# Two-layer compressed interaction network with an MLP head over gathered embeddings

A Trainium2 kernel in raw Bass, and a series of changes to it. Each change is traced through the code, then its result is given.

Pool gathers 32 embedding fields for tiles of 128 batch rows into `emb`; SP writes them to `fields_dram` and loads rotated copies back for 64 blocks of 16 rows. For each block Vector makes two layer-0 and eight layer-1 products in a ring of four `prod` slots, and the Tensor engine accumulates them into `out0` and `out1`. Five layer-1 steps are split: Scalar rounds the product into `zh`, Pool or Vector writes the remainder into `zl`, and three matmul terms replace one. Scalar also applies the ReLUs and replicates the hidden rows into `hrep`, and Vector sums over the embedding dimension into `feat0` and `feat1`, which feed a three-layer MLP at the end. All order between engines comes from counting semaphores such as `prod_made`, `prod_used`, `split_rounded` and `left_used`.

## The inputs

The reference program's inputs, by name, type and shape:

~~~text
dense_ctx: float32 [1024, 16]
ids: int32 [1024, 32]
tbl_0: float32 [125000, 64]
tbl_1: float32 [125000, 64]
tbl_2: float32 [125000, 64]
tbl_3: float32 [1250, 64]
tbl_4: float32 [1000, 64]
tbl_5: float32 [1000, 64]
tbl_6: float32 [12500, 64]
tbl_7: float32 [12500, 64]
tbl_8: float32 [1000, 64]
tbl_9: float32 [12500, 64]
tbl_10: float32 [1000, 64]
tbl_11: float32 [1250, 64]
tbl_12: float32 [12500, 64]
tbl_13: float32 [1250, 64]
tbl_14: float32 [1000, 64]
tbl_15: float32 [1250, 64]
tbl_16: float32 [1000, 64]
tbl_17: float32 [12500, 64]
tbl_18: float32 [12500, 64]
tbl_19: float32 [12500, 64]
tbl_20: float32 [12500, 64]
tbl_21: float32 [1250, 64]
tbl_22: float32 [1000, 64]
tbl_23: float32 [1000, 64]
tbl_24: float32 [1250, 64]
tbl_25: float32 [1000, 64]
tbl_26: float32 [1250, 64]
tbl_27: float32 [1000, 64]
tbl_28: float32 [1250, 64]
tbl_29: float32 [1250, 64]
tbl_30: float32 [1000, 64]
tbl_31: float32 [1000, 64]
W_top1: float32 [208, 512]
b_top1: float32 [512]
W_top2: float32 [512, 256]
b_top2: float32 [256]
W_top3: float32 [256, 1]
L0_rec_W0: float32 [128, 1024]
L0_rec_b0: float32 [128]
L0_rec_W1: float32 [128, 2048]
L0_rec_b1: float32 [128]
~~~

## The kernel

This version passes the check below.

~~~python
import numpy as np
import concourse.bass as bass
from concourse import mybir
from contextlib import ExitStack
F32 = mybir.dt.float32
I32 = mybir.dt.int32
ALU = mybir.AluOpType
ACT = mybir.ActivationFunctionType
AX = mybir.AxisListType
P = 128
BATCH, FIELDS, DIM, DENSE = 1024, 32, 64, 16
OUT = 128
HID = OUT // 2
QUADS = P // FIELDS
ROWS = 16
COLS = ROWS * DIM
BLOCKS = BATCH // ROWS
BANK = 512
HALVES = COLS // BANK
ROTS = FIELDS // QUADS
L0_FULL = ROTS // 2
LOW = ROTS // 2
LEFT = FIELDS // 2
HBLKS = HID // FIELDS
PAIR = 2
HALF = ROTS // PAIR
L0_STEPS = LOW // PAIR
L1_STEPS = HBLKS * HALF
STEPS = L0_STEPS + L1_STEPS
RING = 4
SPLIT = (0, 2, 4, 5, 7)
POOL_SPLIT = (0, 2, 4, 7)
DVE_SPLIT = 5
PARTS = 3
NS, NPS = len(SPLIT), len(POOL_SPLIT)
L1_ORDER = (1, 3, 0, 2, 6, 4, 5, 7)
F32R = mybir.dt.float32r
GROUP = 4
GROUPS = FIELDS // GROUP
AHEAD = 3
TILES = BATCH // P
TILE_BLOCKS = P // ROWS
assert GROUPS == TILE_BLOCKS and HBLKS == HALVES == PAIR
PITCH = BATCH * DIM + 1024
H1, H2 = 512, 256
C1, C2 = H1 // P, H2 // P
MN = BATCH // BANK
def l0_base(n):
    return L0_STEPS + (n - 1) * STEPS
def l1_base(n):
    return n * STEPS + 2 * L0_STEPS
def l1_used(n, k):
    return l1_base(n) + L1_ORDER.index(k) + 1
def is_past(n, m):
    return not isinstance(n, int) or n > m
def is_first(n):
    return not is_past(n, 0)
LAST = BLOCKS - 1
LAST_BASE = l1_base(LAST) - L0_STEPS
L1_SLOT = [l1_base(b) % RING for b in range(2)]
assert 2 * STEPS % RING == 0
def cin_mlp(nc, ids, dense_t, w0_first, w0_second, w0l_first, w0l_second, w1, b0, b1, w_top1, b_top1, w_top2, b_top2, w_top3,
            tables, y):
    ctx = ExitStack()
    with ctx:
        def sb(name, shape, dt=F32):
            return ctx.enter_context(nc.sbuf_tensor(name, shape, dt))
        def pb(name, shape):
            return ctx.enter_context(nc.psum_tensor(name, shape, F32))
        def sem(name):
            return ctx.enter_context(nc.semaphore(name))
        fields_dram = nc.dram_tensor("fields_dram", (2 * FIELDS, PITCH), F32).ap()
        idx_first = sb("idx_first", [P, FIELDS], I32)
        idx = [sb(f"idx{g}", [P, GROUP], I32) for g in range(GROUPS)]
        emb = sb("emb", [P, FIELDS, DIM])
        rot_low = [sb(f"rot_low{b}", [P, LOW, COLS]) for b in range(2)]
        rot_high = sb("rot_high", [P, ROTS - LOW, COLS])
        xrep = sb("xrep", [P, COLS])
        prod = [sb(f"prod{r}", [P, PAIR, COLS]) for r in range(RING)]
        relu = sb("relu", [P, 2, COLS])
        relu0, relu1 = relu[:, 0, :], relu[:, 1, :]
        zh = [sb(f"zh{u}", [P, PAIR, COLS], F32R) for u in range(PARTS)]
        zl = [sb(f"zl{u}", [P, PAIR, COLS], F32R) for u in range(PARTS)]
        left_x = sb("left_x", [P, BANK])
        left_y = sb("left_y", [P, BANK])
        left_z = sb("left_z", [P, BANK])
        left_parts = sb("left_parts", [P, BANK], F32R)
        w0_sb = sb("w0_sb", [P, LOW, OUT])
        w0b_sb = sb("w0b_sb", [P, LOW, OUT])
        w0l_sb = sb("w0l_sb", [P, HALVES, OUT])
        w0lb_sb = sb("w0lb_sb", [P, HALVES, OUT])
        w0l_parts = sb("w0l_parts", [P, HALVES, OUT], F32R)
        w1h = sb("w1h", [P, NS * PAIR, OUT], F32R)
        w1l = sb("w1l", [P, NS * PAIR, OUT], F32R)
        w1_sb = sb("w1_sb", [P, L1_STEPS * PAIR, OUT])
        b0_sb = sb("b0_sb", [P, 1])
        b1_sb = sb("b1_sb", [P, 1])
        wt1_sb = sb("wt1_sb", [P, 2, H1])
        bt1_sb = sb("bt1_sb", [P, C1])
        wt2_sb = sb("wt2_sb", [P, C1, H2])
        bt2_sb = sb("bt2_sb", [P, C2])
        wt3_sb = sb("wt3_sb", [P, C2])
        feat0 = sb("feat0", [P, BATCH])
        feat1 = sb("feat1", [P, BATCH])
        y_sb = sb("y_sb", [1, BATCH])
        h1_sb = [prod[c // PAIR][:, c % PAIR, :] for c in range(C1)]
        h2_sb = relu
        out0 = pb("out0", [P, COLS])
        out1 = pb("out1", [P, COLS])
        hrep = pb("hrep", [P, HBLKS, COLS])
        banks = [hrep[:, j // HALVES, (j % HALVES) * BANK:(j % HALVES + 1) * BANK] for j in range(4)] + \
                [out0[:, j * BANK:(j + 1) * BANK] for j in range(2)] + \
                [out1[:, j * BANK:(j + 1) * BANK] for j in range(2)]
        idx_first_loaded = sem("idx_first_loaded")
        idx_loaded = [sem(f"idx_loaded{g}") for g in range(GROUPS)]
        group_started = sem("group_started")
        gathered = [sem(f"gathered{g}") for g in range(GROUPS)]
        scratch_written = [sem(f"scratch_written{g}") for g in range(GROUPS)]
        xrep_loaded = sem("xrep_loaded")
        left_loaded = sem("left_loaded")
        rot_low_loaded = [[sem(f"rot_low_loaded{b}_{t}") for t in range(L0_STEPS)] for b in range(2)]
        rot_high_loaded = [sem(f"rot_high_loaded{t}") for t in range(L0_STEPS, HALF)]
        w0_loaded = sem("w0_loaded")
        w1_loaded = sem("w1_loaded")
        bias_loaded = sem("bias_loaded")
        top_loaded = sem("top_loaded")
        w0_folded = sem("w0_folded")
        w0l_rounded = sem("w0l_rounded")
        w0l_split = sem("w0l_split")
        w1_rounded = sem("w1_rounded")
        w1_split = sem("w1_split")
        zeroed = sem("zeroed")
        prod_made = sem("prod_made")
        prod_used = sem("prod_used")
        split_rounded = sem("split_rounded")
        pool_split_made = sem("pool_split_made")
        dve_split_made = sem("dve_split_made")
        left_made = sem("left_made")
        left_rounded = sem("left_rounded")
        left_split = sem("left_split")
        left_used = sem("left_used")
        relu0_made = sem("relu0_made")
        relu1_made = sem("relu1_made")
        hrep_made = sem("hrep_made")
        sum0_made = sem("sum0_made")
        sum1_made = sem("sum1_made")
        h1_done = sem("h1_done")
        h1_made = sem("h1_made")
        h2_done = sem("h2_done")
        h2_made = sem("h2_made")
        y_done = sem("y_done")
        y_made = sem("y_made")
        y_stored = sem("y_stored")
        block = ctx.enter_context(nc.Block())
        def split_made(n, k):
            if k == DVE_SPLIT:
                return dve_split_made, n + 1
            return pool_split_made, n * NPS + (POOL_SPLIT.index(k) + 1)
        def over_tiles(eng, period, end):
            full = TILES - 2
            with eng.Fori(0, full) as i:
                for v in range(TILE_BLOCKS):
                    period(i * TILE_BLOCKS + v, v, i + (1 + (v + AHEAD) // GROUPS))
            start = full * TILE_BLOCKS
            tail = start + TILE_BLOCKS - 1
            for n in range(start, tail):
                v = n % TILE_BLOCKS
                period(n, v, TILES - 1 if v + AHEAD < GROUPS else None)
            pairs = (end - tail) // 2
            with eng.Fori(0, pairs) as i:
                for u in range(2):
                    period(i * 2 + (tail + u), TILE_BLOCKS - 1 + u, None)
            for n in range(tail + 2 * pairs, end):
                period(n, n % TILE_BLOCKS, None)
        @block.gpsimd
        def _(pool):
            def gather(f, src, c):
                pool.indirect_dma_start(
                    out=emb[:, f, :], out_offset=None, in_=tables[f],
                    in_offset=bass.IndirectOffsetOnAxis(ap=src[:, c:c + 1], axis=0),
                ).then_inc(gathered[f // GROUP], 16)
            def load_idx(g, tile):
                pool.dma_start(idx[g][:, :], ids[bass.ds(tile * P, P), g * GROUP:(g + 1) * GROUP]
                               ).then_inc(idx_loaded[g], 16)
            def gather_group(g, tile):
                pool.wait_ge(idx_loaded[g], tile * 16)
                pool.sem_inc(group_started, 1)
                for c in range(GROUP):
                    gather(g * GROUP + c, idx[g], c)
            def split(n, k, slot):
                u = SPLIT.index(k)
                pool.wait_ge(split_rounded, n * NS + (u + 1))
                pool.tensor_tensor(zl[u % PARTS][:, :, :], prod[(slot + k) % RING][:, :, :],
                                   zh[u % PARTS][:, :, :].bitcast(F32), ALU.subtract).then_inc(pool_split_made, 1)
            def period(n, v, tile):
                slot = L1_SLOT[v % 2]
                if tile is not None:
                    g = (v + AHEAD) % GROUPS
                    gather_group(g, tile)
                    if not (isinstance(tile, int) and g == GROUPS - 1):
                        after, tile_after = (g + 1) % GROUPS, tile + (g + 1) // GROUPS
                        pool.wait_ge(scratch_written[after], tile_after * 32)
                        load_idx(after, tile_after)
                for k in POOL_SPLIT:
                    split(n, k, slot)
            pool.wait_ge(idx_first_loaded, 16)
            for f in range(FIELDS):
                gather(f, idx_first, f)
            for g in range(AHEAD + 1):
                load_idx(g, 1)
            for g in range(AHEAD):
                pool.wait_ge(scratch_written[g], 32)
                gather_group(g, 1)
            pool.wait_ge(scratch_written[AHEAD], 32)
            over_tiles(pool, period, LAST)
            for k in POOL_SPLIT:
                split(LAST, k, LAST_BASE)
        @block.sync
        def _(sp):
            def write_scratch(t, g):
                sp.wait_ge(gathered[g], (t + 1) * (16 * GROUP))
                for c in range(2):
                    row = c * FIELDS + g * GROUP
                    sp.dma_start(
                        fields_dram[row:row + GROUP, bass.ds(t * (P * DIM), P * DIM)].rearrange(
                            "f (p d) -> p f d", d=DIM),
                        emb[:, g * GROUP:(g + 1) * GROUP, :]).then_inc(scratch_written[g], 16)
            def scratch_ready(n):
                for g in range(GROUPS):
                    sp.wait_ge(scratch_written[g], n * (32 // TILE_BLOCKS) + 32)
            def load_rotations(n, t, tile, loaded):
                for q in range(QUADS):
                    row = t * PAIR * QUADS + q
                    rows = fields_dram[row:row + FIELDS, bass.ds(n * COLS, COLS)]
                    both = bass.AP(tensor=rows.tensor, offset=rows.offset,
                                   ap=[[PITCH, FIELDS], [QUADS * PITCH, PAIR], [1, COLS]])
                    sp.dma_start(tile[q * FIELDS:(q + 1) * FIELDS, :, :], both).then_inc(loaded, 16)
            def load_l0(n, b, new_tile=False):
                cols = bass.ds(n * COLS, COLS)
                if not is_first(n):
                    sp.wait_ge(left_made, n)
                if new_tile:
                    scratch_ready(n)
                for tile, row in ((left_x, 0), (left_y, LEFT)):
                    for q in range(QUADS):
                        sp.dma_start(tile[q * FIELDS:(q + 1) * FIELDS, :],
                                     fields_dram[row:row + LEFT, cols].rearrange("i (h c) -> h i c", h=HALVES)
                                     ).then_inc(left_loaded, 16)
                if not is_first(n):
                    sp.wait_ge(prod_made, l0_base(n - 1) + L0_STEPS if is_past(n, 1) else L0_STEPS)
                for q in range(QUADS):
                    sp.dma_start(xrep[q * FIELDS:(q + 1) * FIELDS, :], fields_dram[0:FIELDS, cols]
                                 ).then_inc(xrep_loaded, 16)
                for t in range(L0_STEPS):
                    if is_past(n, 1):
                        sp.wait_ge(prod_made, l1_base(n - 2) + (HALF + t + 1))
                    load_rotations(n, t, rot_low[b][:, t * PAIR:(t + 1) * PAIR, :], rot_low_loaded[b][t])
            def load_high(n):
                for t in range(L0_STEPS, HALF):
                    if not is_first(n):
                        sp.wait_ge(prod_made, l1_base(n - 1) + (HALF + t + 1))
                    at = (t - L0_STEPS) * PAIR
                    load_rotations(n, t, rot_high[:, at:at + PAIR, :], rot_high_loaded[t - L0_STEPS])
            def period(n, v, tile):
                load_l0(n + 2, v % 2, new_tile=v == TILE_BLOCKS - 2)
                load_high(n + 1)
                if tile is not None:
                    write_scratch(tile, (v + AHEAD) % GROUPS)
            sp.dma_start(idx_first[:, :], ids[0:P, :]).then_inc(idx_first_loaded, 16)
            for g in range(GROUPS):
                write_scratch(0, g)
            for n in range(2):
                load_l0(n, n, new_tile=n == 0)
            load_high(0)
            for g in range(AHEAD):
                write_scratch(1, g)
            over_tiles(sp, period, LAST - 1)
            load_high(LAST)
            sp.wait_ge(y_made, MN)
            sp.dma_start(y.rearrange("b o -> o b"), y_sb[0:1, :]).then_inc(y_stored, 16)
            sp.wait_ge(y_stored, 16)
        @block.scalar
        def _(act):
            act.dma_start(w0_sb[:, :, :], w0_first).then_inc(w0_loaded, 16)
            act.dma_start(w0b_sb[:, :, :], w0_second).then_inc(w0_loaded, 16)
            act.dma_start(w0l_sb[:, :, :], w0l_first).then_inc(w0_loaded, 16)
            act.dma_start(w0lb_sb[:, :, :], w0l_second).then_inc(w0_loaded, 16)
            act.dma_start(b0_sb[:, :], b0).then_inc(bias_loaded, 16)
            act.dma_start(b1_sb[:, :], b1).then_inc(bias_loaded, 16)
            act.dma_start(w1_sb[:, :, :], w1).then_inc(w1_loaded, 16)
            act.wait_ge(zeroed, 1)
            act.dma_start(feat0[0:DENSE, :], dense_t).then_inc(top_loaded, 16)
            act.dma_start(wt1_sb[:, :, :], w_top1).then_inc(top_loaded, 16)
            act.dma_start(bt1_sb[:, :], b_top1).then_inc(top_loaded, 16)
            act.dma_start(wt2_sb[:, :, :], w_top2).then_inc(top_loaded, 16)
            act.dma_start(bt2_sb[:, :], b_top2).then_inc(top_loaded, 16)
            act.dma_start(wt3_sb[:, :], w_top3).then_inc(top_loaded, 16)
            def finish_l0(n):
                act.wait_ge(left_used, n + 1)
                if not is_first(n):
                    act.wait_ge(sum0_made, n)
                act.activation(relu0[HID:P, :], out0[HID:P, :], ACT.Relu,
                               bias=b0_sb[HID:P, :]).then_inc(relu0_made, 1)
            def replicate_h(n, j):
                if j == 0:
                    act.wait_ge(left_used, n + 1)
                if not is_first(n):
                    act.wait_ge(prod_made, l1_base(n - 1) + (j + 1) * HALF)
                for q in range(QUADS):
                    h = slice(j * FIELDS, (j + 1) * FIELDS)
                    act.activation(hrep[q * FIELDS:(q + 1) * FIELDS, j, :], out0[h, :], ACT.Relu,
                                   bias=b0_sb[h, :]).then_inc(hrep_made, 1)
            def finish_l1(n, base=None):
                base = l1_base(n) if base is None else base
                act.wait_ge(prod_used, base + L1_STEPS)
                if not is_first(n):
                    act.wait_ge(sum1_made, n)
                act.activation(relu1[:, :], out1[:, :], ACT.Relu, bias=b1_sb[:, :]).then_inc(relu1_made, 1)
            def round_left(n):
                act.wait_ge(left_made, n + 1)
                if not is_first(n):
                    act.wait_ge(left_used, n)
                act.activation(left_parts[:, :], left_z[:, :], ACT.Copy).then_inc(left_rounded, 1)
            def round_split(n, k, slot, base=None):
                base = l1_base(n) if base is None else base
                u = SPLIT.index(k)
                act.wait_ge(prod_made, base + (k + 1))
                if u >= PARTS:
                    act.wait_ge(prod_used, base + (L1_ORDER.index(SPLIT[u - PARTS]) + 1))
                elif not is_first(n):
                    before = max(w for w in range(NS) if w % PARTS == u)
                    act.wait_ge(prod_used, l1_used(n - 1, SPLIT[before]))
                act.activation(zh[u % PARTS][:, :, :], prod[(slot + k) % RING][:, :, :],
                               ACT.Copy).then_inc(split_rounded, 1)
            def period(n, b):
                slot = L1_SLOT[b]
                round_left(n + 1)
                round_split(n, SPLIT[0], slot)
                if not is_first(n):
                    finish_l1(n - 1)
                round_split(n, SPLIT[1], slot)
                replicate_h(n + 1, 0)
                round_split(n, SPLIT[2], slot)
                round_split(n, SPLIT[3], slot)
                finish_l0(n + 1)
                round_split(n, SPLIT[4], slot)
                replicate_h(n + 1, 1)
            act.wait_ge(w0_folded, 4)
            act.activation(w0l_parts[:, :, :], w0l_sb[:, :, :], ACT.Copy).then_inc(w0l_rounded, 1)
            act.wait_ge(w1_loaded, 16)
            for u in range(NS):
                act.activation(w1h[:, u * PAIR:(u + 1) * PAIR, :],
                               w1_sb[:, SPLIT[u] * PAIR:(SPLIT[u] + 1) * PAIR, :], ACT.Copy).then_inc(w1_rounded, 1)
            act.wait_ge(bias_loaded, 32)
            round_left(0)
            finish_l0(0)
            replicate_h(0, 0)
            replicate_h(0, 1)
            for n in range(3):
                period(n, n % 2)
            with act.Fori(1, BLOCKS // 2 - 1) as i:
                period(i * 2 + 1, 1)
                period(i * 2 + 2, 0)
            finish_l1(LAST - 1)
            for u in range(NS):
                round_split(LAST, SPLIT[u], LAST_BASE, LAST_BASE)
            finish_l1(LAST, LAST_BASE)
            act.wait_ge(top_loaded, 96)
            for j in range(C1 * MN):
                c, half = j // MN, j % MN
                act.wait_ge(h1_done, j + 1)
                act.activation(h1_sb[c][:, half * BANK:(half + 1) * BANK], banks[j], ACT.Relu,
                               bias=bt1_sb[:, c:c + 1]).then_inc(h1_made, 1)
            for j in range(C2 * MN):
                c, half = j // MN, j % MN
                act.wait_ge(h2_done, j + 1)
                act.activation(h2_sb[:, c, half * BANK:(half + 1) * BANK], banks[j], ACT.Relu,
                               bias=bt2_sb[:, c:c + 1]).then_inc(h2_made, 1)
            for half in range(MN):
                act.wait_ge(y_done, half + 1)
                act.activation(y_sb[0:1, half * BANK:(half + 1) * BANK], banks[C2 * MN + half][0:1, :],
                               ACT.Copy).then_inc(y_made, 1)
        @block.vector
        def _(dve):
            nc.vector.memset(feat0[:, :], 0.0).then_inc(zeroed, 1)
            dve.wait_ge(w0_loaded, 64)
            for rows, k in ((slice(FIELDS, HID), slice(0, 1)), (slice(HID, P), slice(0, 1)), (slice(0, P), slice(1, LOW))):
                nc.vector.tensor_tensor(w0_sb[rows, k, :], w0_sb[rows, k, :], w0b_sb[rows, k, :],
                                        ALU.add).then_inc(w0_folded, 1)
            nc.vector.tensor_tensor(w0l_sb[:, :, :], w0l_sb[:, :, :], w0lb_sb[:, :, :], ALU.add).then_inc(w0_folded, 1)
            dve.wait_ge(w0l_rounded, 1)
            for q in (1, 3):
                rows = slice(q * FIELDS, (q + 1) * FIELDS)
                nc.vector.tensor_tensor(w0l_parts[rows, :, :], w0l_sb[rows, :, :],
                                        w0l_parts[rows, :, :].bitcast(F32), ALU.subtract).then_inc(w0l_split, 1)
            for u in range(NS):
                dve.wait_ge(w1_rounded, u + 1)
                nc.vector.tensor_tensor(w1l[:, u * PAIR:(u + 1) * PAIR, :],
                                        w1_sb[:, SPLIT[u] * PAIR:(SPLIT[u] + 1) * PAIR, :],
                                        w1h[:, u * PAIR:(u + 1) * PAIR, :].bitcast(F32),
                                        ALU.subtract).then_inc(w1_split, 1)
            def twice(ap):
                return ap.unsqueeze(1).broadcast_to([P, PAIR, COLS])
            def product(slot, in0, in1):
                nc.vector.tensor_tensor(prod[slot % RING][:, :, :], in0, in1, ALU.mult).then_inc(prod_made, 1)
            def wait_l1_freed(n, k):
                if k in SPLIT:
                    dve.wait_ge(*split_made(n, k))
                else:
                    dve.wait_ge(prod_used, l1_used(n, k))
            def products_l0(n, b, slot, nth, before=None):
                dve.wait_ge(left_loaded, (n + 1) * (2 * 16 * QUADS))
                if not is_first(n):
                    dve.wait_ge(left_split, n)
                nc.vector.tensor_tensor(left_z[:, :], left_x[:, :], left_y[:, :], ALU.mult).then_inc(left_made, 1)
                dve.wait_ge(xrep_loaded, (n + 1) * (16 * QUADS))
                for t in range(L0_STEPS):
                    dve.wait_ge(rot_low_loaded[b][t], nth * (16 * QUADS))
                    if before is not None:
                        wait_l1_freed(before, L1_STEPS - RING + t)
                    product(slot + t, twice(xrep[:, :]), rot_low[b][:, t * PAIR:(t + 1) * PAIR, :])
                    if t == 0:
                        dve.wait_ge(left_rounded, n + 1)
                        nc.vector.tensor_tensor(left_parts[HID:P, :], left_z[HID:P, :],
                                                left_parts[HID:P, :].bitcast(F32), ALU.subtract).then_inc(left_split, 1)
            def split(n, slot):
                u = SPLIT.index(DVE_SPLIT)
                dve.wait_ge(split_rounded, n * NS + (u + 1))
                nc.vector.tensor_tensor(zl[u % PARTS][:, :, :], prod[(slot + DVE_SPLIT) % RING][:, :, :],
                                        zh[u % PARTS][:, :, :].bitcast(F32), ALU.subtract).then_inc(dve_split_made, 1)
            def products_l1(n, b, slot, base, l0_steps=L0_STEPS):
                for k in range(L1_STEPS):
                    j, t = k // HALF, k % HALF
                    if t == 0:
                        dve.wait_ge(hrep_made, n * (HBLKS * QUADS) + (j + 1) * QUADS)
                    if j == 0 and t >= L0_STEPS:
                        dve.wait_ge(rot_high_loaded[t - L0_STEPS], (n + 1) * (16 * QUADS))
                    if k >= RING:
                        if k - RING in SPLIT:
                            dve.wait_ge(*split_made(n, k - RING))
                        else:
                            dve.wait_ge(prod_used, base + (L1_ORDER.index(k - RING) + 1))
                    elif k >= RING - l0_steps:
                        dve.wait_ge(prod_used, base + (k - RING + 1))
                    elif is_first(n):
                        dve.wait_ge(prod_used, base + (k - RING + 1))
                    else:
                        wait_l1_freed(n - 1, L1_STEPS - RING + l0_steps + k)
                    tiles, at = (rot_low[b], t) if t < L0_STEPS else (rot_high, t - L0_STEPS)
                    product(slot + k, twice(hrep[:, j, :]), tiles[:, at * PAIR:(at + 1) * PAIR, :])
                    if k == L1_STEPS - 1:
                        split(n, slot)
                    if k == 5 and not is_first(n):
                        sum_l1(n - 1)
            def sum_l0(n):
                dve.wait_ge(relu0_made, n + 1)
                nc.vector.tensor_reduce(feat0[HID:P, bass.ds(n * ROWS, ROWS)],
                                        relu0[HID:P, :].rearrange("p (r d) -> p r d", d=DIM),
                                        AX.X, ALU.add).then_inc(sum0_made, 1)
            def sum_l1(n):
                dve.wait_ge(relu1_made, n + 1)
                nc.vector.tensor_reduce(feat1[:, bass.ds(n * ROWS, ROWS)],
                                        relu1[:, :].rearrange("p (r d) -> p r d", d=DIM),
                                        AX.X, ALU.add).then_inc(sum1_made, 1)
            def period(n, b, nth_next):
                products_l0(n + 1, 1 - b, L1_SLOT[b] - L0_STEPS, nth_next, None if is_first(n) else n - 1)
                sum_l0(n)
                products_l1(n, b, L1_SLOT[b], l1_base(n))
            products_l0(0, 0, 0, 1)
            period(0, 0, 1)
            with dve.Fori(0, BLOCKS // 2 - 1) as i:
                period(i * 2 + 1, 1, i + 2)
                period(i * 2 + 2, 0, i + 2)
            sum_l0(LAST)
            products_l1(LAST, LAST % 2, LAST_BASE, LAST_BASE, 0)
            sum_l1(LAST)
        @block.tensor
        def _(pe):
            def step(slot, s, w, out, start, stop):
                pe.wait_ge(prod_made, s + 1)
                for j in range(PAIR):
                    for half in range(HALVES):
                        c = slice(half * BANK, (half + 1) * BANK)
                        mm = nc.tensor.matmul(out[:, c], w[:, j, :], prod[slot % RING][:, j, c],
                                              start=start and j == 0, stop=stop and j == PAIR - 1)
                mm.then_inc(prod_used, 1)
            def matmuls_l0(n, s, slot):
                if not is_first(n):
                    pe.wait_ge(relu0_made, n)
                    pe.wait_ge(hrep_made, n * (HBLKS * QUADS))
                for t in range(L0_STEPS):
                    step(slot + t, s + t, w0_sb[:, t * PAIR:(t + 1) * PAIR, :], out0, t == 0, False)
                pe.wait_ge(left_split, n + 1)
                for half in range(HALVES):
                    mm = nc.tensor.matmul(out0[:, half * BANK:(half + 1) * BANK], w0l_parts[:, half, :],
                                          left_parts[:, :], start=False, stop=True)
                mm.then_inc(left_used, 1)
            def matmuls_l1(n, s, slot):
                if not is_first(n):
                    pe.wait_ge(relu1_made, n)
                for at, k in enumerate(L1_ORDER):
                    start, stop = at == 0, at == L1_STEPS - 1
                    if k not in SPLIT:
                        step(slot + k, s + k, w1_sb[:, k * PAIR:(k + 1) * PAIR, :], out1, start, stop)
                        continue
                    u = SPLIT.index(k)
                    pe.wait_ge(*split_made(n, k))
                    for j in range(PAIR):
                        for part, (w, z) in enumerate(((w1h, zh[u % PARTS]), (w1l, zh[u % PARTS]), (w1h, zl[u % PARTS]))):
                            for half in range(HALVES):
                                c = slice(half * BANK, (half + 1) * BANK)
                                mm = nc.tensor.matmul(out1[:, c], w[:, u * PAIR + j, :], z[:, j, c],
                                                      start=start and j == 0 and part == 0,
                                                      stop=stop and j == PAIR - 1 and part == 2)
                    mm.then_inc(prod_used, 1)
            def period(n, b):
                matmuls_l0(n + 1, l0_base(n + 1), L1_SLOT[b] - L0_STEPS)
                matmuls_l1(n, l1_base(n), L1_SLOT[b])
            pe.wait_ge(w0_folded, 4)
            pe.wait_ge(w0l_split, 2)
            matmuls_l0(0, 0, 0)
            pe.wait_ge(w1_split, NS)
            period(0, 0)
            with pe.Fori(0, BLOCKS // 2 - 1) as i:
                period(i * 2 + 1, 1)
                period(i * 2 + 2, 0)
            matmuls_l1(LAST, LAST_BASE, LAST_BASE)
            pe.wait_ge(top_loaded, 96)
            pe.wait_ge(sum0_made, BLOCKS)
            pe.wait_ge(sum1_made, BLOCKS)
            for c in range(C1):
                for half in range(MN):
                    cols = slice(half * BANK, (half + 1) * BANK)
                    for k, feat in enumerate((feat0, feat1)):
                        mm = nc.tensor.matmul(banks[c * MN + half], wt1_sb[:, k, c * P:(c + 1) * P], feat[:, cols],
                                              start=k == 0, stop=k == 1)
                    mm.then_inc(h1_done, 1)
            pe.wait_ge(h1_made, C1 * MN)
            for c in range(C2):
                for half in range(MN):
                    cols = slice(half * BANK, (half + 1) * BANK)
                    for k in range(C1):
                        mm = nc.tensor.matmul(banks[c * MN + half], wt2_sb[:, k, c * P:(c + 1) * P],
                                              h1_sb[k][:, cols], start=k == 0, stop=k == C1 - 1)
                    mm.then_inc(h2_done, 1)
            pe.wait_ge(h2_made, C2 * MN)
            for half in range(MN):
                cols = slice(half * BANK, (half + 1) * BANK)
                for k in range(C2):
                    mm = nc.tensor.matmul(banks[C2 * MN + half][0:1, :], wt3_sb[:, k:k + 1], h2_sb[:, k, cols],
                                          start=k == 0, stop=k == C2 - 1)
                mm.then_inc(y_done, 1)
def lay_out(inputs):
    a = {name: np.asarray(v) for name, v in inputs.items()}
    i = np.arange(FIELDS)
    w0 = a["L0_rec_W0"].reshape(OUT, FIELDS, FIELDS)
    w1 = a["L0_rec_W1"].reshape(OUT, HID, FIELDS)
    first = np.stack([w0[:, i, (i + r) % FIELDS].T for r in range(LEFT + 1)])
    second = np.stack([w0[:, (i + r) % FIELDS, i].T for r in range(LEFT + 1)])
    w1r = np.stack([np.stack([w1[:, j * FIELDS + i, (i + r) % FIELDS].T for j in range(HBLKS)])
                    for r in range(FIELDS)])
    full = lambda w: w[:LEFT].reshape(LOW, P, OUT).transpose(1, 0, 2)
    def left(w):
        t = np.zeros((QUADS, HALVES, LEFT, HALVES, OUT), w.dtype)
        for half in range(HALVES):
            t[:, half, :, half, :] = w[LEFT, :LEFT]
        return t.reshape(P, HALVES, OUT)
    top1 = a["W_top1"]
    pad = np.zeros((HID - DENSE, H1), top1.dtype)
    tile0 = np.concatenate([top1[HID + OUT:], pad, top1[:HID]])
    return {
        "ids": a["ids"], "dense_t": a["dense_ctx"].T,
        "w0_first": full(first), "w0_second": full(second),
        "w0l_first": left(first), "w0l_second": left(second),
        "w1": w1r.reshape(ROTS, QUADS, HBLKS, FIELDS, OUT).transpose(1, 3, 2, 0, 4).reshape(P, L1_STEPS * PAIR, OUT),
        "b0": a["L0_rec_b0"].reshape(P, 1), "b1": a["L0_rec_b1"].reshape(P, 1),
        "w_top1": np.stack([tile0, top1[HID:HID + OUT]], axis=1),
        "b_top1": a["b_top1"].reshape(C1, P).T,
        "w_top2": a["W_top2"].reshape(C1, P, H2).transpose(1, 0, 2),
        "b_top2": a["b_top2"].reshape(C2, P).T,
        "w_top3": a["W_top3"].reshape(C2, P).T,
        **{f"tbl_{f}": a[f"tbl_{f}"] for f in range(FIELDS)},
    }
def kernel(**inputs):
    import concourse.bacc as bacc
    from concourse.bass_utils import run_bass_kernel_spmd
    nc = bacc.Bacc("TRN2", target_bir_lowering=False, num_devices=1)
    arrays, aps = {}, {}
    for name, a in lay_out(inputs).items():
        a = np.ascontiguousarray(a)
        arrays[f"in_{name}"] = a
        aps[name] = nc.dram_tensor(f"in_{name}", a.shape, mybir.dt.from_np(a.dtype), kind="ExternalInput").ap()
    y = nc.dram_tensor("out_y", (BATCH, 1), F32, kind="ExternalOutput").ap()
    tables = [aps.pop(f"tbl_{f}") for f in range(FIELDS)]
    cin_mlp(nc, tables=tables, y=y, **aps)
    r = run_bass_kernel_spmd(nc, [arrays], core_ids=[0])
    return r.results[0]["out_y"]
~~~

## The check

Each version is built for the chip and then run in the instruction-level simulator with its race detector on. The run must end, and the outputs must be finite and agree with the reference within bounds. A version can fail by a data race (a PSUM bank conflict among them), a semaphore race, a deadlock, NaN or inf, wrong values, a read of memory that it has not written, or a refusal by the build. The simulator fills memory that was never written with NaN and refuses most reads of bytes that still belong to an earlier tile.

## Change 1, to the kernel above

~~~diff
--- before.py
+++ after.py
@@ -28,12 +28,12 @@
 L1_STEPS = HBLKS * HALF
 STEPS = L0_STEPS + L1_STEPS
 RING = 4
-SPLIT = (0, 2, 4, 5, 7)
-POOL_SPLIT = (0, 2, 4, 7)
+SPLIT = (0, 2, 4, 5, 6)
+POOL_SPLIT = (0, 2, 4, 6)
 DVE_SPLIT = 5
 PARTS = 3
 NS, NPS = len(SPLIT), len(POOL_SPLIT)
-L1_ORDER = (1, 3, 0, 2, 6, 4, 5, 7)
+L1_ORDER = (1, 0, 3, 2, 5, 4, 7, 6)
 F32R = mybir.dt.float32r
 GROUP = 4
 GROUPS = FIELDS // GROUP
@@ -194,6 +194,7 @@
                                    zh[u % PARTS][:, :, :].bitcast(F32), ALU.subtract).then_inc(pool_split_made, 1)
             def period(n, v, tile):
                 slot = L1_SLOT[v % 2]
+                split(n, POOL_SPLIT[0], slot)
                 if tile is not None:
                     g = (v + AHEAD) % GROUPS
                     gather_group(g, tile)
@@ -201,7 +202,7 @@
                         after, tile_after = (g + 1) % GROUPS, tile + (g + 1) // GROUPS
                         pool.wait_ge(scratch_written[after], tile_after * 32)
                         load_idx(after, tile_after)
-                for k in POOL_SPLIT:
+                for k in POOL_SPLIT[1:]:
                     split(n, k, slot)
             pool.wait_ge(idx_first_loaded, 16)
             for f in range(FIELDS):
@@ -302,8 +303,6 @@
                 act.activation(relu0[HID:P, :], out0[HID:P, :], ACT.Relu,
                                bias=b0_sb[HID:P, :]).then_inc(relu0_made, 1)
             def replicate_h(n, j):
-                if j == 0:
-                    act.wait_ge(left_used, n + 1)
                 if not is_first(n):
                     act.wait_ge(prod_made, l1_base(n - 1) + (j + 1) * HALF)
                 for q in range(QUADS):
@@ -333,17 +332,17 @@
                 act.activation(zh[u % PARTS][:, :, :], prod[(slot + k) % RING][:, :, :],
                                ACT.Copy).then_inc(split_rounded, 1)
             def period(n, b):
-                slot = L1_SLOT[b]
                 round_left(n + 1)
-                round_split(n, SPLIT[0], slot)
                 if not is_first(n):
                     finish_l1(n - 1)
-                round_split(n, SPLIT[1], slot)
+                for k in SPLIT:
+                    if k < HALF:
+                        round_split(n, k, L1_SLOT[b])
+                finish_l0(n + 1)
                 replicate_h(n + 1, 0)
-                round_split(n, SPLIT[2], slot)
-                round_split(n, SPLIT[3], slot)
-                finish_l0(n + 1)
-                round_split(n, SPLIT[4], slot)
+                for k in SPLIT:
+                    if k >= HALF:
+                        round_split(n, k, L1_SLOT[b])
                 replicate_h(n + 1, 1)
             act.wait_ge(w0_folded, 4)
             act.activation(w0l_parts[:, :, :], w0l_sb[:, :, :], ACT.Copy).then_inc(w0l_rounded, 1)
@@ -448,9 +447,9 @@
                         wait_l1_freed(n - 1, L1_STEPS - RING + l0_steps + k)
                     tiles, at = (rot_low[b], t) if t < L0_STEPS else (rot_high, t - L0_STEPS)
                     product(slot + k, twice(hrep[:, j, :]), tiles[:, at * PAIR:(at + 1) * PAIR, :])
-                    if k == L1_STEPS - 1:
+                    if k == DVE_SPLIT + 1:
                         split(n, slot)
-                    if k == 5 and not is_first(n):
+                    if k == 2 and not is_first(n):
                         sum_l1(n - 1)
             def sum_l0(n):
                 dve.wait_ge(relu0_made, n + 1)
~~~

The change splits step 6 instead of step 7, reorders `L1_ORDER`, moves Pool's first split ahead of the gather, rearranges the Scalar and Vector work within `period` and `products_l1`, and drops a `left_used` wait from `replicate_h`. Two things are to be checked: whether `replicate_h` reads `out0` only after that block's `left_parts` matmuls, and whether `sum_l1` at `k == 2` gets `relu1_made` without a circular wait.

Scalar's `period` calls `finish_l0(n + 1)` directly before `replicate_h(n + 1, 0)`, and `finish_l0` opens with a wait for `left_used`, here at n + 2. That count rises once per block, on the second `left_parts` matmul. Scalar's queue is strict FIFO (the Trainium skill, "PSUM — Partial Sum Buffer"), so both replications follow the wait. `matmuls_l0(n + 2)` waits for `hrep_made` at 8(n + 2), so `out0` is not overwritten while it is read.

At `k == 2`, `sum_l1(n - 1)` needs `relu1_made` at n, from `finish_l1(n - 1)`. On Scalar only `round_left(n + 1)` precedes that call in its `period`, and its `left_made` comes from `products_l0`, earlier on Vector. `finish_l1(n - 1)` waits for `prod_used` at `l1_base(n - 1) + 8`. Those eight steps use block n - 1's products, its five roundings in the previous Scalar `period`, Pool's four splits and Vector's split after product 6. None needs a layer-1 product of block n, so no circle forms.

Verdict: it passes the check.

Result: the version passed the check.

## Change 2, to the kernel above

~~~diff
--- before.py
+++ after.py
@@ -333,17 +333,17 @@
                 act.activation(zh[u % PARTS][:, :, :], prod[(slot + k) % RING][:, :, :],
                                ACT.Copy).then_inc(split_rounded, 1)
             def period(n, b):
-                slot = L1_SLOT[b]
                 round_left(n + 1)
-                round_split(n, SPLIT[0], slot)
                 if not is_first(n):
                     finish_l1(n - 1)
-                round_split(n, SPLIT[1], slot)
+                for k in SPLIT:
+                    if k < HALF:
+                        round_split(n, k, L1_SLOT[b])
+                finish_l0(n + 1)
                 replicate_h(n + 1, 0)
-                round_split(n, SPLIT[2], slot)
-                round_split(n, SPLIT[3], slot)
-                finish_l0(n + 1)
-                round_split(n, SPLIT[4], slot)
+                for k in SPLIT:
+                    if k >= HALF:
+                        round_split(n, k, L1_SLOT[b])
                 replicate_h(n + 1, 1)
             act.wait_ge(w0_folded, 4)
             act.activation(w0l_parts[:, :, :], w0l_sb[:, :, :], ACT.Copy).then_inc(w0l_rounded, 1)
~~~

The Scalar engine's `period` now runs `finish_l1` right after `round_left`, rounds the splits below `HALF`, runs `finish_l0` and `replicate_h(n + 1, 0)`, and then rounds the remaining splits. Two things are to be checked: whether `finish_l1(n - 1)` gets its `prod_used` count without a rounding issued after it, and whether `finish_l0(n + 1)` gets `left_used` without the roundings of steps 4, 5 and 7.

`finish_l1(n - 1)` waits for `prod_used` at `l1_base(n - 1) + 8` and `sum1_made` at n - 1. The eight matmul steps use the products of block n - 1, its five roundings, all in the previous Scalar `period`, Pool's four splits, which wait for `split_rounded` up to 5n, and Vector's split after product 7. `sum_l1(n - 2)` stands at `k == 5` of block n - 1. No rounding of block n is in this chain.

`finish_l0(n + 1)` waits for `left_used` at n + 2 and `sum0_made` at n + 1. The Tensor engine runs `matmuls_l0(n + 1)` before `matmuls_l1(n)`. It needs `relu0_made` and `hrep_made` of block n, from the previous Scalar `period`, two products, and `left_split`, fed by `round_left(n + 1)` at the head of this one. Those products take ring slots freed by the splits of steps 4 and 5 in block n - 1, and `sum_l0(n)` precedes `products_l1`. Steps 4, 5 and 7 of block n play no part, so the wait ends.

Verdict: it passes the check.

Result: the version passed the check.

## Change 3, on top of change 1

~~~diff
--- before.py
+++ after.py
@@ -144,6 +144,7 @@
         hrep_made = sem("hrep_made")
         sum0_made = sem("sum0_made")
         sum1_made = sem("sum1_made")
+        feat0_made = sem("feat0_made")
         h1_done = sem("h1_done")
         h1_made = sem("h1_made")
         h2_done = sem("h2_done")
@@ -194,7 +195,8 @@
                                    zh[u % PARTS][:, :, :].bitcast(F32), ALU.subtract).then_inc(pool_split_made, 1)
             def period(n, v, tile):
                 slot = L1_SLOT[v % 2]
-                split(n, POOL_SPLIT[0], slot)
+                for k in POOL_SPLIT:
+                    split(n, k, slot)
                 if tile is not None:
                     g = (v + AHEAD) % GROUPS
                     gather_group(g, tile)
@@ -202,8 +204,6 @@
                         after, tile_after = (g + 1) % GROUPS, tile + (g + 1) // GROUPS
                         pool.wait_ge(scratch_written[after], tile_after * 32)
                         load_idx(after, tile_after)
-                for k in POOL_SPLIT[1:]:
-                    split(n, k, slot)
             pool.wait_ge(idx_first_loaded, 16)
             for f in range(FIELDS):
                 gather(f, idx_first, f)
~~~

In Pool's `period` all of the `POOL_SPLIT` splits now come before the gather and the index load, and a semaphore `feat0_made` is allocated that nothing uses. Two things are to be checked: whether the `gathered` counts that `write_scratch` awaits are reached without a cycle through `split_rounded`, and whether `gather_group` overwrites its part of `emb` only after the matching `scratch_written` count.

Pool's `period` for block n reaches its gather after the split of step 6, which waits for `split_rounded` at 5n + 5. That needs products 0 to 6 of block n and the layer-0 products of n + 1, hence loads through block n + 1. SP issues those in its `period` for n - 1 or earlier. The `write_scratch` that awaits this gather, with `gathered[g]` at 64(t + 1), ends SP's `period` for n. The loads ahead of it need products through 7, which wait for splits 0 and 2 and not for the gather. No cycle closes.

After each gather in `period` but the last, Pool executes `pool.wait_ge(scratch_written[after], tile_after * 32)` and loads the indices of the group that the next `period` gathers. `write_scratch` adds 32 per tile, in two DMAs of 16, so that count means the group's earlier tiles have left `emb`. Before the loop, `pool.wait_ge(scratch_written[AHEAD], 32)` covers the first group. The splits now between wait and gather do not touch `emb`.

Verdict: it passes the check.

Result: the version passed the check.

## Change 4, to the kernel above

~~~diff
--- before.py
+++ after.py
@@ -33,7 +33,7 @@
 DVE_SPLIT = 5
 PARTS = 3
 NS, NPS = len(SPLIT), len(POOL_SPLIT)
-L1_ORDER = (1, 3, 0, 2, 6, 4, 5, 7)
+L1_ORDER = (1, 0, 3, 2, 5, 4, 7, 6)
 F32R = mybir.dt.float32r
 GROUP = 4
 GROUPS = FIELDS // GROUP
~~~

The change replaces `L1_ORDER`, so the Tensor engine takes the layer-1 steps as 1, 0, 3, 2, 5, 4, 7, 6, with the splits as they were. Two things are to be checked: whether each `prod_used` count awaited before reusing `prod` or `zh` covers the matmuls reading that buffer, and whether unsplit step 6, now last, is released without a circular wait.

The Tensor engine adds one to `prod_used` per step, and matmuls complete in program order (the Trainium skill, "TensorE: Matmul & The Clock Gate"), so a count covers every earlier step. The `prod_used` waits for a single layer-1 step take their numbers from `L1_ORDER.index`. Steps 0 and 5 share `zh[0]`; rounding 5 waits for `base` + 2, after steps 1 and 0. Steps 2 and 7 share `zh[1]`; rounding 7 waits for `base` + 4. The next block's roundings 0, 2 and 4 wait for places 5, 7 and 6, those of steps 5, 7 and 4. Products 5 and 7 wait for steps 1 and 3 at `base` + 1 and `base` + 3.

Step 6 is awaited by product 0 of the next block, at `l1_base(n - 1) + 8`. Product 7 of block n - 1 needed only three of that block's steps, so Vector's split came before step 5 was due. The previous Scalar `period` holds all five roundings, and Pool's last split follows rounding 7. Nothing there uses a layer-1 product of block n, so the eighth count arrives.

Verdict: it passes the check.

Result: the version passed the check.

## Change 5, to the kernel above

~~~diff
--- before.py
+++ after.py
@@ -201,7 +201,7 @@
                         after, tile_after = (g + 1) % GROUPS, tile + (g + 1) // GROUPS
                         pool.wait_ge(scratch_written[after], tile_after * 32)
                         load_idx(after, tile_after)
-                for k in POOL_SPLIT:
+                for k in POOL_SPLIT[1:]:
                     split(n, k, slot)
             pool.wait_ge(idx_first_loaded, 16)
             for f in range(FIELDS):
~~~

Pool's `period` now loops over `POOL_SPLIT[1:]`, so it issues the splits of steps 2, 4 and 7, while the splits of the `LAST` block stay as they were. Two things are to be checked: whether `zl[0]` holds the remainder of step 0 when `matmuls_l1` reads it, and whether `pool_split_made` counts the splits that `split_made` assigns to each value.

In block 0 Pool's first split is that of step 2: it waits for `split_rounded` at 2, writes `zl[1]` and raises `pool_split_made` to 1. For step 0 `split_made` returns 0 · 4 + 1 = 1, so the Tensor engine's wait for step 0, third in `L1_ORDER`, is met by the wrong split. Its matmuls with `part` 2 then read `zl[0]`.

Two lines can write `zl[0]`: Pool's split of step 0, which block 0 no longer issues, and Vector's split of step 5, index 3. The latter waits for `split_rounded` at 4, and rounding 5 waits for `prod_used` at 4 + 3 = 7, which step 0 itself raises. So the matmul reads `zl[0]` before anything has written it.

The count is a second fault. Step 7 of block 0 asks for 4 and block 0 gives 3; the next split waits for a rounding behind `finish_l1(0)`, which waits for step 7. That circle comes later, since step 7 is last in `L1_ORDER`.

Verdict: it reads memory that it has not written, or goes out of bounds.

Result: the version read memory that it had not written, or went out of bounds.

~~~text
RuntimeError: Attempt to read data for sbuf tensor zl0 (id: 28) accessed memory that's uninitialized
~~~
